# A change to a kernel

A Trainium2 kernel in raw Bass. Each change is traced through the code before it is run; then its result is given, and at the end why.

## The inputs

The reference program's inputs, by name, type and shape:

~~~text
L0_attn_x: float32 [2, 1024, 128]
L0_attn_Wq: float32 [128, 128]
L0_attn_Wk: float32 [128, 32]
L0_attn_Wv: float32 [128, 32]
L0_attn_Wo: float32 [128, 128]
L0_ffn_w_freq_real: float32 [128, 128]
L0_ffn_w_freq_imag: float32 [128, 128]
L0_ffn_bias: float32 [128]
L1_attn_W_qkv: float32 [128, 384]
L1_attn_W_out: float32 [128, 128]
L1_ffn_sim_matrix: float32 [128, 16]
L1_ffn_gates: float32 [16]
L1_ffn_q_proj: float32 [16, 128, 128]
L1_ffn_k_proj: float32 [16, 128, 128]
L1_ffn_v_proj: float32 [16, 128, 128]
L1_ffn_o_proj: float32 [16, 128, 128]
~~~

## The kernel

This version passes the check below. Parts that the changes do not touch are left out, as marked.

~~~python
from contextlib import ExitStack
import numpy as np
import concourse.bass as bass
from concourse import mybir
F32 = mybir.dt.float32
BF16 = mybir.dt.bfloat16
F32R = mybir.dt.float32r
ALU = mybir.AluOpType
ACT = mybir.ActivationFunctionType
AX_X = mybir.AxisListType.X
P = 128
D = 128
NB, S = 2, 1024
NT = NB * S // P
QUAD = 4
NQ = NT // QUAD
QN = QUAD * P
H, DH = 16, 8
G, HG = 4, 4
# ... lines 20 to 27 stand in the diff
K_MAX0 = N_BIAS + ROWS0
K_EXP0 = K_MAX0 + 2
STRIP = 32
NH = NB * H
NU = NH * KB
OW = S // 4
# ... lines 34 to 48 stand in the diff
def build(nc, x, wq, wk, wv, wo, w_re, w_im, bias, w_qkv, w_out, sim, gates, p_q, p_k, p_v, p_o,
          ident, c_cos, c_sin, c_nsin, slopes, kpos, rank, out):
    scale = float(DH) ** -0.5
# ... lines 52 to 59 stand in the diff
        def sem(name):
            return ctx.enter_context(nc.semaphore(name))
        ident_sb = sb("ident_sb", [P, P])
        ones = sb("ones", [P, P])
# ... lines 64 to 71 left out
        sim_sb, sim_n = sb("sim_sb", [P, E]), sb("sim_n", [P, E])
        gate_sb = sb("gate_sb", [P, E])
        share, bias_r = sb("share", [P, P], F32R), sb("bias_r", [P, D], F32R)
        rank_sb = sb("rank_sb", [P, E])
        half = sb("half", [P, NT])
        phalf = sb("phalf", [P, NT])
        xa = sb("xa", [P, NT, D])
# ... lines 79 to 88 stand in the diff
        rec0 = sb("rec0", [P, 2, H, 4])
        st = sb("st", [P, NQ, QUAD, 6])
# ... lines 91 to 95 left out
        def bank(n, count=1):
            return psum[n // 4][:, n % 4 * QN:(n % 4 + count) * QN]
        rt = [sb(f"rt{n}", [P, NT, E]) for n in range(6)]
# ... lines 99 to 106 left out
        mx_all = sb("mx_all", [P, 2, KB], F32, first_attention)
        mx_parts = sb("mx_parts", [P, 2, 2 * KB], F32R, first_attention)
# ... lines 109 to 118 stand in the diff
        attentions.close()
        k_stage = xb[:].rearrange("p t d -> p (t d)")[:, 0:S]
        slope_stage = xb[:].rearrange("p t d -> p (t d)")[:, S:S + H]
        w_hi = sb("w_hi", [P, E * (W3 + D)], F32R)
        w_lo = sb("w_lo", [P, E * (W3 + D)], F32R)
# ... lines 124 to 144 left out
        ld_c, ld_w1, ld_bias, ld_we = (sem(n) for n in ("ld_c", "ld_w1", "ld_bias", "ld_we"))
        w1_scaled, bias_step, bias_set = sem("w1_scaled"), sem("bias_step"), sem("bias_set")
        const_set = sem("const_set")
# ... lines 148 to 150 left out
        dve_step = sem("dve_step")
        xT_ps = [sem(f"xT_ps{n}") for n in range(2)]
# ... lines 153 to 162 stand in the diff
        first_in, first_rest_in = sem("first_in"), sem("first_rest_in")
        reps_in = [sem(f"reps_in{n}") for n in range(K_RING)]
        max0_ps, max0_done, mx_all_set = sem("max0_ps"), sem("max0_done"), sem("mx_all_set")
        mx_hi_set, mx_parts_set, mx_T_ps = sem("mx_hi_set"), sem("mx_parts_set"), sem("mx_T_ps")
        mrow0_set = sem("mrow0_set")
        mrow0_in = [sem(f"mrow0_in{n}") for n in range(2)]
# ... lines 169 to 179 stand in the diff
        ln_var = [sem(f"ln_var{n}") for n in range(3)]
        ln_std = [sem(f"ln_std{n}") for n in range(3)]
# ... lines 182 to 189 stand in the diff
        lg_ps, gate_exp, nrm_root = sem("lg_ps"), sem("gate_exp"), sem("nrm_root")
# ... lines 191 to 195 left out
        w_hi_set, w_lo_set, op_hi_set = sem("w_hi_set"), sem("w_lo_set"), sem("op_hi_set")
# ... lines 197 to 204 left out
        z_ps, w_set, fin_var, fin_std, fin_set = (
# ... lines 206 to 213 stand in the diff
            return bank(4 * b + (2 if f or part else 0), 2)
        def flip_bank(q):
            return bank(2 * q)
# ... lines 217 to 222 left out
        def weight_piece(ap, i):
            n, e = i // 4, i % 4 * WE
            if n == 3:
                return ap[:, E * W3 + e * D:E * W3 + (e + WE) * D].rearrange("p (e n) -> p e n", e=WE)
            return ap[:, 0:E * W3].rearrange("p (e n) -> p e n", e=E)[:, e:e + WE, n * D:(n + 1) * D]
# ... lines 228 to 238 stand in the diff
            xv = x.rearrange("b (t p) d -> p (b t) d", p=P)
            for q in range(NQ):
                sp.dma_start(xa[:, q * QUAD:(q + 1) * QUAD, :], xv[:, q * QUAD:(q + 1) * QUAD, :]).then_inc(ld_x[q], 16)
                if q == 0:
                    sp.dma_start(ident_sb[:], ident).then_inc(ld_c, 16)
                    sp.dma_start(w_qkv0[:, 0, :], wq).then_inc(ld_c, 16)
                    sp.dma_start(w_qkv0[:, 1, :].rearrange("p (r n) -> p r n", r=HG),
                                 wk.unsqueeze(1).broadcast_to([P, HG, G * DH])).then_inc(ld_c, 16)
                    sp.dma_start(w_qkv0[:, 2, 0:G * DH], wv).then_inc(ld_c, 16)
# ... lines 248 to 250 left out
            for dst, src in ((cos_sb, c_cos), (sin_sb, c_sin), (nsin_sb, c_nsin), (wre_sb, w_re), (wim_sb, w_im)):
                sp.dma_start(dst[:], src).then_inc(ld_dft, 16)
            def store_q0(q):
# ... lines 254 to 264 stand in the diff
                    r0 = STRIP * (strip + a) + N_BIAS
                    sp.dma_start(q0[r0:r0 + ROWS0, g * HG * QN:(g + 1) * HG * QN].bitcast(F32),
                                 dq0[:, :, b, a, g * HG:(g + 1) * HG].rearrange("i d h n -> (i d) (h n)")
                                 ).then_inc(landed[c % K_RING], 16)
                    sp.dma_start(k0[r0:r0 + ROWS0, (c % K_RING) * S:(c % K_RING + 1) * S].bitcast(F32),
                                 dk0[:, :, c, :].rearrange("i d n -> (i d) n")).then_inc(landed[c % K_RING], 16)
            def load_first():
                for a in range(2):
                    r0 = STRIP * a + N_BIAS
# ... lines 274 to 277 left out
                for a in range(2):
                    r0 = STRIP * a + N_BIAS
# ... lines 280 to 286 left out
            def store_max(j):
                h = j % H
                sp.wait_ge(mrow0_set, j + 1)
                for a in range(2):
                    row = STRIP * (2 + a) + K_MAX0
                    dst = q0[row:row + 2, h * QN:(h + 1) * QN].bitcast(F32)
# ... lines 293 to 323 stand in the diff
            sp.wait_ge(rows_set, 2)
# ... lines 325 to 331 left out
            for dst, src in ((wo_sb, wo), (w_qkv1, w_qkv), (wout_sb, w_out), (sim_sb, sim), (rank_sb, rank)):
                sp.dma_start(dst[:], src).then_inc(ld_w1, 16)
            sp.dma_start(bias_sb[:], bias.unsqueeze(0).broadcast_to([P, D])).then_inc(ld_bias, 16)
            sp.dma_start(gate_sb[:], gates.unsqueeze(0).broadcast_to([P, E])).then_inc(ld_bias, 16)
            stored0(1)
            def load_piece(i):
                p, e = (p_q, p_k, p_v, p_o)[i // 4], i % 4 * WE
                sp.dma_start(weight_piece(big, i), p[e:e + WE].rearrange("e c h -> c e h")).then_inc(ld_we, 16)
            for j in range(NH):
                store_max(j)
                c = j // HG + 1
                if j % HG == 0 and K_RING <= c < NS:
                    sp.wait_ge(s0_ps, HG * KB * (c - K_RING + 1))
                    load_scores(c)
                c = (j + 2) // HG + 1
# ... lines 347 to 377 stand in the diff
                    at = sp.snap(q * QUAD)
                    sp.wait_ge(fin_set, q + 3)
                    sp.dma_start(out_t[:, bass.ds(at, QUAD), :], y_out[:, u]).then_inc(stored[u], 16)
# ... lines 381 to 383 left out
        def _(pool):
            steps = [0]
            def fill(ap, value):
                pool.memset(ap, value).then_inc(const_set, 1)
                steps[0] += 1
                pool.wait_ge(const_set, steps[0])
# ... lines 390 to 395 left out
            pool.tensor_copy(k0[:].rearrange("p (r n) -> p r n", n=S),
                             k_stage.unsqueeze(1).broadcast_to([P, K_RING, S])).then_inc(rows_set, 1)
            def store_k0(q):
                b, c0 = q // 2, (q % 2) * QN
# ... lines 400 to 413 stand in the diff
            for q in range(2):
                store_k0(q)
            pool.tensor_copy(q0[:, HG * QN:].rearrange("p (h n) -> p h n", n=QN),
                             slope_stage[:, HG:].unsqueeze(2).broadcast_to([P, H - HG, QN])).then_inc(rest_set, 1)
# ... lines 418 to 435 left out
            def second_parts(first, last):
                for n in range(first, last):
                    at = slice(n * WC, (n + 1) * WC)
                    pool.wait_ge(w_hi_set, n + 1)
                    pool.tensor_tensor(w_lo[:, at], big[:, at], w_hi[:, at].bitcast(F32), ALU.subtract).then_inc(
                        w_lo_set, 1)
            for j in range(NH):
# ... lines 443 to 445 left out
                parts = mx_parts[:, j % 2, :].rearrange("p (a o i) -> p o a i", a=2, o=2)
                top = mx_all[:, j % 2, :].rearrange("p (a i) -> p a i", a=2)
                pool.tensor_scalar(parts[:, 0], top, -1.0, None, ALU.mult).then_inc(mx_hi_set, 1)
                pool.wait_ge(mx_hi_set, j + 1)
# ... lines 450 to 474 stand in the diff
            for q in range(NQ):
                root(2, q)
            second_parts(NWC // 2, 3 * NWC // 4)
            for b in range(NB):
                tiles = slice(b * KB, (b + 1) * KB)
                pool.wait_ge(nrm_ss[b], NQ // NB)
                pool.tensor_tensor(r1[0][:, tiles], r1[0][:, tiles], phalf[:, tiles], ALU.pow).then_inc(nrm_root, 1)
            second_parts(3 * NWC // 4, NWC)
            def op_second(t, a, u):
                pool.tensor_tensor(op_lo[:, a, u, :], xT[:, bass.ds(t * P, P)], op_hi[:, a, u, :].bitcast(F32),
                                   ALU.subtract).then_inc(xc_set, 1)
# ... lines 486 to 491 left out
            def k_second(t):
                pool.wait_ge(kq_sb, t + 4 + 1)
                pool.sem_inc(pool_step, 1)
                at = bass.ds(t * P, P)
# ... lines 496 to 567 left out
        def _(pe):
# ... lines 569 to 708 left out
            def qkv_products(q):
# ... lines 710 to 717 left out
                for t in range(QUAD):
                    for odd in range(2):
                        mm = pe.matmul(values[KSEG * odd:KSEG * (odd + 1), t * KSEG:(t + 1) * KSEG],
# ... lines 721 to 726 left out
            for n in range(-AHEAD, NU + 2):
# ... lines 728 to 750 left out
                elif k == 12:
# ... lines 752 to 757 stand in the diff
            ffn_products(1)
# ... lines 759 to 764 stand in the diff
            qkv_products(1)
            att_T(3)
# ... lines 767 to 787 stand in the diff
                    mm.then_inc(at_ps[1], 1)
                for q in range(NQ):
# ... lines 790 to 875 stand in the diff
                tiles_T(xb, q, bank(q)).then_inc(x3T_ps, 1)
            pe.wait_ge(sim_ready, 1)
            for t in range(NT):
                if t % KB == 0:
                    pe.wait_ge(x3T_sb, 2 * (t // KB) + 2)
                mm = pe.matmul(bank(7)[:, t * E:(t + 1) * E], xT[:, t * P:(t + 1) * P], sim_n[:], start=True, stop=True)
            mm.then_inc(lg_ps, 1)
            pe.wait_ge(w_lo_set, NWC)
# ... lines 884 to 888 left out
            def to_channels(pair, a):
                pe.wait_ge(tok_set, 2 * pair + 2)
                pe.wait_ge(kq_sb, 2 * pair + 2)
                for u in range(2):
                    for n in range(2):
                        mm = pe.transpose(bank(4 + a)[:, (2 * u + n) * P:(2 * u + n + 1) * P],
# ... lines 895 to 915 left out
            def scores(t, u):
                pe.wait_ge(q_set, t + 1)
                pe.wait_ge(p_set, t + 1)
                for i in range(2):
                    at = bass.ds(t // KB * S + i * QN, QN)
# ... lines 921 to 985 left out
        def _(act):
            def copy(dst, src):
                return act.activation(dst, src, ACT.Copy)
# ... lines 989 to 1032 left out
            def normalise(n, q, dst):
                act.wait_ge(ln_nb[n], q + 1)
                for t in range(QUAD):
                    ins = act.activation(dst[:, tile(q, t), :], res_bank(n, q)[:, t * D:(t + 1) * D], ACT.Identity,
                                         bias=nb[:, q, t:t + 1], scale=rstd[:, q, t:t + 1])
                ins.then_inc(ln_out[n], 1)
# ... lines 1039 to 1042 left out
            def x2_copy(q):
                act.wait_ge(xT_ps[1], q + 1)
                copy(xT[:, q * QN:(q + 1) * QN], flip_bank(q))
                if q >= 2:
                    act.wait_ge(qk_ps[1], q - 1)
                copy(xs[:, q % 2, :].rearrange("p (r two i) -> p r two i", two=2, i=16),
# ... lines 1049 to 1094 stand in the diff
                attT_copy(q, bank(q), at_ps[1], at_sb[1])
            def x3_copy(q):
                act.wait_ge(x3T_ps, q + 1)
                copy(xT[:].rearrange("p (t n) -> p t n", n=P)[:, tiles(q), :],
# ... lines 1099 to 1227 left out
        def _(dve):
            steps = [0]
            def link(ins):
                steps[0] += 1
                ins.then_inc(dve_step, 1)
                dve.wait_ge(dve_step, steps[0])
            dve.wait_ge(ld_c, 4 * 16)
            dve.tensor_scalar(w_qkv0[:, 0, :], w_qkv0[:, 0, :], scale, None, ALU.mult).then_inc(wq_scaled, 1)
            dve.wait_ge(ld_rows, 2 * 16)
            dve.tensor_copy(q0[:, 0:HG * QN].rearrange("p (h n) -> p h n", n=QN),
                            slope_stage[:, 0:HG].unsqueeze(2).broadcast_to([P, HG, QN])).then_inc(rows_set, 1)
            for q in range(NQ):
                dve.wait_ge(hi_set, q + 1)
                if q >= 2:
# ... lines 1242 to 1263 stand in the diff
                dve.wait_ge(max0_done, (j + 1) * KB)
                dve.reduce_max(mx_all[:, j % 2, :].rearrange("p (a i) -> p a i", a=2), mx2[:, j % 2], AX_X).then_inc(
                    mx_all_set, 1)
            for m in range(NU):
                j, i, kh = m // KB, m % KB // 2, m % 2
                dve.wait_ge(max0_ps, m + 1)
                dve.reduce_max(mx2[:, j % 2, :, i, kh], bank(2 * (m % 2), 2).rearrange("p (a n) -> p a n", a=2),
                               AX_X).then_inc(max0_done, 1)
                if m % KB == KB - 1:
                    head_max(j)
            def stats(n, q, ready):
                dve.wait_ge(ready, q + 1)
                for t in range(QUAD):
                    ins = dve.bn_stats(st[:, q, t, :], res_bank(n, q)[:, t * D:(t + 1) * D])
                link(ins)
                for t in range(QUAD):
                    ins = dve.bn_aggr(mv[:, q, t, :], st[:, q, t, :])
                link(ins)
                dve.tensor_scalar(ve[:, q, :], mv[:, q, :, 1], EPS, None, ALU.add).then_inc(ln_var[n], 1)
            def shift(n, q):
                dve.wait_ge(ln_std[n], q + 1)
                dve.scalar_tensor_tensor(out=nb[:, q, :], in0=mv[:, q, :, 0], scalar=-1.0, in1=rstd[:, q, :],
                                         op0=ALU.mult, op1=ALU.mult).then_inc(ln_nb[n], 1)
            def heads0(q, part):
                b, f = q // 2, q % 2
                at = slice(8 * part, 8 * part + 8)
                dve.wait_ge(ot0_ps, 2 * q + part + 1)
                o = half_banks(b, f, part).rearrange("p (h r c) -> p h r c", r=4, c=32)
                if b:
                    dve.wait_ge(ot0_read, 2 * f + part + 1)
                link(dve.reciprocal(rec0[:, f, at], o[:, :, :, DH]))
                dve.tensor_tensor(xT[:, q * QN:(q + 1) * QN].rearrange("p (r h d) -> p h r d", r=4, h=H)[:, at],
                                  o[:, :, :, 0:DH], rec0[:, f, at].unsqueeze(3).broadcast_to([P, 8, 4, DH]),
                                  ALU.mult).then_inc(ot0_read, 1)
# ... lines 1298 to 1303 left out
            def x2_copy(q):
                dve.wait_ge(xT_ps[1], q + 1)
                dve.tensor_copy(xT[:, q * QN:(q + 1) * QN], flip_bank(q))
                dve.tensor_copy(xs[:, q % 2, :].rearrange("p (r two i) -> p r two i", two=2, i=16),
                                kept(flip_bank(q), QN // 64)).then_inc(xT_sb[1], 1)
            def normalise(n, q, dst):
                dve.wait_ge(ln_nb[n], q + 1)
                for t in range(QUAD):
                    ins = dve.tensor_scalar(dst[:, tile(q, t), :], res_bank(n, q)[:, t * D:(t + 1) * D],
                                            rstd[:, q, t:t + 1], nb[:, q, t:t + 1], ALU.mult, ALU.add)
                ins.then_inc(ln_out[n], 1)
# ... lines 1315 to 1327 left out
            stats(1, 0, fm_ps)
            stats(0, 1, wo_ps[0])
# ... lines 1330 to 1372 stand in the diff
                dve.sem_inc(sim_root, 1)
                dve.wait_ge(gate_exp, 1)
                link(dve.tensor_scalar(gate_sb[:], gate_sb[:], 1.0, None, ALU.add))
                link(dve.reciprocal(gate_sb[:], gate_sb[:]))
            def sim_scale():
                dve.wait_ge(sim_root_done, 1)
                link(dve.tensor_scalar(sim_n[:], sim_n[:], 1e-12, None, ALU.max))
# ... lines 1380 to 1410 stand in the diff
                shift(2, q - 1)
            shift(2, NQ - 1)
            for q in range(NQ - 1):
                xq, sq = xb[:, tiles(q), :], xa[:, tiles(q), :]
                dve.wait_ge(ln_out[2], q + 1)
                link(dve.tensor_tensor(sq, xq, xq, ALU.mult))
                dve.reduce_sum(r1[0][:, tiles(q)], sq, AX_X).then_inc(nrm_ss[q // 2], 1)
# ... lines 1418 to 1587 left out
~~~

## The check

Each version is built for the chip and then run in the instruction-level simulator with its race detector on. The run must end, and the outputs must be finite and agree with the reference within bounds. A version can fail by a data race, a semaphore race, a deadlock, NaN or inf, wrong values, a read of memory that it has not written, or a refusal by the build. The simulator fills memory that was never written with NaN and refuses most reads of bytes that still belong to an earlier tile. The race detector takes semaphore waits and drains, with what follows from them, as order. Queue order serves between TensorE's matmuls and transposes, except in the row-tile case below; on another engine it does not order a compute instruction's write after an earlier compute instruction's read, whatever the distance. It also counts as data races, when nothing orders them, two engines on one PSUM bank and 32-partition quadrant, reads included; two matmuls from different row tiles of one tiling mode into one bank and quadrant; and two Pool instructions in which different Q7 cores both read or both write the same 16 partitions, the cores being counted from each operand's start partition. A wait on an engine's compute instruction covers its earlier compute instructions. Most reads of SBUF or PSUM bytes last written under another tensor's name are refused, padding included.

## Change 1, to the kernel above

~~~diff
--- before.py
+++ after.py
@@ -20,8 +20,6 @@
 NS = NB * G
 KB = S // P
 SEG, KSEG = 128, 64
-PARTS = 3
-ROWS = PARTS * PARTS * DH
 N_BIAS = 2
 PAIRS = 3
 ROWS0 = PAIRS * DH
@@ -34,15 +32,12 @@
 P_RING = 8
 K_RING = 2
 AHEAD = 14
-MAX_ROW = ROWS
-K_MAX = ROWS
-K_EXP = ROWS + 2
-RING = 4
-STEPS = KB * HG
+HALF = 64
+NK = QN // 2
+M_RING = 2
 E = 16
 EPS = 1e-5
 W3 = 3 * D
-K_STORES = (1, PARTS)
 WC, NWC = 1024, 8
 WE, PIECES = 4, 16
 YR = 4
@@ -52,8 +47,6 @@
     scale_moe = float(D) ** -0.5
     dq0 = nc.dram_tensor("q_parts_0", [PAIRS, DH, NB, 2, H, QN], F32).ap()
     dk0 = nc.dram_tensor("k_parts_0", [PAIRS, DH, NS, S], F32).ap()
-    dq1 = nc.dram_tensor("q_parts_1", [PARTS * DH, NH, S], BF16).ap()
-    dk1 = nc.dram_tensor("k_parts_1", [PARTS * DH, NH, S // 2], BF16).ap()
     with ExitStack() as ctx:
         def sb(name, shape, dt=F32, over=ctx):
             return over.enter_context(nc.sbuf_tensor(name, shape, dt))
@@ -79,10 +72,13 @@
         xb = sb("xb", [P, NT, D])
         xT = sb("xT", [P, NT * P])
         probs = sb("probs", [P, 2, HG * S])
-        o_seg = probs[:, 1, :]
+        p_seg = probs[:, 0, 0:2 * S].rearrange("p (u n) -> p u n", u=2)
+        pT_seg = probs[:, 0, 2 * S:4 * S].rearrange("p (u n) -> p u n", u=2)
+        qk = probs[:, 1, 0:NQ * (QN + NK)].rearrange("p (q n) -> p q n", q=NQ)
+        k_heads = probs[:, 1, NQ * (QN + NK):].rearrange("p (u n) -> p u n", u=M_RING)
         probs0 = probs[:].rearrange("p a (u n) -> p (a u) n", n=S)
-        mx = sb("mx", [P, STEPS])
-        mrow = sb("mrow", [STEPS, 2, P], BF16)
+        mx = sb("mx", [P, 2, H])
+        row_sums, strip = sb("row_sums", [P, H]), sb("strip", [P, 8])
         attT = sb("attT", [P, 2, QN])
         xs = sb("xs", [P, 2, QN // 2])
         rec = sb("rec", [P, 2, H])
@@ -109,10 +105,7 @@
         mrow0 = sb("mrow0", [2 * KB, 2, P], F32R, first_attention)
         first_attention.close()
         attentions = ExitStack()
-        q_rep = sb("q_rep", [P, RING * HG * S], BF16, attentions)
-        k_rep1 = sb("k_rep1", [P, RING * HG * S // 2], BF16, attentions)
-        qk_r = sb("qk_r", [P, 2 * QN], F32, attentions)
-        qk_p = sb("qk_p", [P, 2, PARTS, 2 * QN], BF16, attentions)
+        sb("weight_space", [P, 2 * E * (W3 + D)], F32, attentions)
         v_blk = sb("v_blk", [P, NT * 8 * 32], F32, attentions)
         v_all = v_blk[:, 0:NS * KB * 32]
         big = sb("big", [P, NS * S], F32, attentions)
@@ -153,10 +146,9 @@
         xT_sb = [sem(f"xT_sb{n}") for n in range(2)]
         qk_ps = [sem(f"qk_ps{n}") for n in range(2)]
         hi_set, lo_set = sem("hi_set"), sem("lo_set")
-        part_set = [sem("part1_hi"), sem("part1_mid"), sem("qk_split1")]
-        qk_split = part_set[2]
-        q_out = [[sem(f"q_out{n}_{odd}") for odd in range(2)] for n in range(2)]
-        k_out = [[sem(f"k_out{n}_{odd}") for odd in range(2)] for n in range(2)]
+        strip_set, qk_set, k_heads_set = sem("strip_set"), sem("qk_set"), sem("k_heads_set")
+        q_out = [sem(f"q_out{odd}") for odd in range(2)]
+        k_out = [sem(f"k_out{odd}") for odd in range(2)]
         v_ps = [sem(f"v_ps{n}") for n in range(2)]
         v_sb = [sem(f"v_sb{n}") for n in range(2)]
         repm_in = [sem(f"repm_in{n}") for n in range(K_RING)]
@@ -169,11 +161,9 @@
         s0_ps, s0_free, p0_free, o0_free = (
             sem(n) for n in ("s0_ps", "s0_free", "p0_free", "o0_free"))
         ot0_ps, ot0_read = sem("ot0_ps"), sem("ot0_read")
-        seg_max_ps, seg_max_done, seg_max_all = sem("seg_max_ps"), sem("seg_max_done"), sem("seg_max_all")
-        mrow_set, mrow_in = sem("mrow_set"), sem("mrow_in")
-        seg_s_ps, seg_s_free, seg_p_free, seg_o_free = (
-            sem(n) for n in ("seg_s_ps", "seg_s_free", "seg_p_free", "seg_o_free"))
-        ot_ps, ot_read = sem("ot_ps"), sem("ot_read")
+        seg_ps, seg_max_done, seg_less, seg_exp = sem("seg_ps"), sem("seg_max_done"), sem("seg_less"), sem("seg_exp")
+        seg_pT_ps, seg_pT_sb, seg_out_ps = sem("seg_pT_ps"), sem("seg_pT_sb"), sem("seg_out_ps")
+        ot_read = sem("ot_read")
         at_ps = [sem(f"at_ps{n}") for n in range(2)]
         at_sb = [sem(f"at_sb{n}") for n in range(2)]
         wo_ps = [sem(f"wo_ps{n}") for n in range(2)]
@@ -182,8 +172,6 @@
         ln_nb = [sem(f"ln_nb{n}") for n in range(3)]
         ln_out = [sem(f"ln_out{n}") for n in range(3)]
         ft_ps, ft_sb, fm_ps = sem("ft_ps"), sem("ft_sb"), sem("fm_ps")
-        qk_read = sem("qk_read")
-        rep1_in = [sem(f"rep1_in{n}") for n in range(RING)]
         x3T_ps, x3T_sb = sem("x3T_ps"), sem("x3T_sb")
         sim_sq, sim_ss, sim_root, sim_root_done, sim_ready = (
             sem(n) for n in ("sim_sq", "sim_ss", "sim_root", "sim_root_done", "sim_ready"))
@@ -206,8 +194,6 @@
             sem(n) for n in ("z_ps", "w_set", "fin_var", "fin_std", "fin_set"))
         stored = [sem(f"stored{n}") for n in range(2)]
         out_t = out.rearrange("b (t p) d -> p (b t) d", p=P)
-        words = mybir.dt.uint32
-        two_ones = 0x3F803F80
         def o_bank():
             return bank(7)
         def half_banks(b, f, part):
@@ -228,11 +214,12 @@
         def kept(ap, units):
             return bass.AP(ap.tensor, ap.offset, [list(ap.ap[0]), [2 * 32, units], [32 + 1, 2], [2, 16]])
         def parts0_stored(engine, q):
-            engine.wait_ge(q_out[0][q % 2], q // 2 * PAIRS * 16)
-            engine.wait_ge(k_out[0][q % 2], q // 2 * PAIRS * 16)
-        def parts1_stored(engine, q):
-            engine.wait_ge(q_out[1][q % 2], q // 2 * PARTS * 16)
-            engine.wait_ge(k_out[1][q % 2], q // 2 * PARTS * 16)
+            engine.wait_ge(q_out[q % 2], q // 2 * PAIRS * 16)
+            engine.wait_ge(k_out[q % 2], q // 2 * PAIRS * 16)
+        def seg_bank(t, n, count=1):
+            return bank((4 if t >= 6 and t % 2 else 0) + n, count)
+        def before(t):
+            return t - 1 if t <= 6 else t - 2
         block = ctx.enter_context(nc.Block())
         @block.sync
         def _(sp):
@@ -254,11 +241,11 @@
                 for i, (part, ready) in enumerate(((qk_hi, hi_set), (qk_hi, hi_set), (qk_lo, lo_set))):
                     sp.wait_ge(ready, q + 1)
                     sp.dma_start(dq0[i, :, q // 2, q % 2].rearrange("d h n -> h d n"),
-                                 part[:, q % 2, 0:QN].bitcast(F32)).then_inc(q_out[0][q % 2], 16)
+                                 part[:, q % 2, 0:QN].bitcast(F32)).then_inc(q_out[q % 2], 16)
             def stored0(b):
                 for odd in range(2):
-                    sp.wait_ge(q_out[0][odd], (b + 1) * PAIRS * 16)
-                    sp.wait_ge(k_out[0][odd], (b + 1) * PAIRS * 16)
+                    sp.wait_ge(q_out[odd], (b + 1) * PAIRS * 16)
+                    sp.wait_ge(k_out[odd], (b + 1) * PAIRS * 16)
             def load_group(c, strip, landed):
                 b, g = c // G, c % G
                 for a in range(2):
@@ -293,31 +280,6 @@
                     sp.dma_start(dst.rearrange("o (r n) -> o r n", n=P),
                                  mrow0[KB * a:KB * (a + 1), j % 2, :].bitcast(F32)
                                  ).then_inc(mrow0_in[j % 2], 16)
-            def store_q1(q):
-                b, c0 = q // 2, (q % 2) * QN
-                for i in range(PARTS):
-                    sp.wait_ge(part_set[i], q + 1)
-                    sp.dma_start(dq1[i * DH:(i + 1) * DH, b * H:(b + 1) * H, c0:c0 + QN].rearrange("d h n -> h d n"),
-                                 qk_p[:, q % 2, i, 0:QN]).then_inc(q_out[1][q % 2], 16)
-            def stored1(b):
-                for odd in range(2):
-                    sp.wait_ge(q_out[1][odd], (b + 1) * PARTS * 16)
-                    sp.wait_ge(k_out[1][odd], (b + 1) * PARTS * 16)
-            def load_rep(s):
-                slot, n = s % RING, S * HG // 2
-                sp.dma_start(q_rep[0:ROWS, slot * HG * S:(slot + 1) * HG * S],
-                             dq1[:, s * HG:(s + 1) * HG].rearrange("r h n -> r (h n)").unsqueeze(1).broadcast_to(
-                                 [PARTS * DH, PARTS, HG * S])).then_inc(rep1_in[slot], 16)
-                part = dk1[:, s * HG:(s + 1) * HG].rearrange("(j d) h n -> d j (h n)", j=PARTS)
-                for i in range(PARTS):
-                    r0 = i * PARTS * DH
-                    sp.dma_start(k_rep1[r0:r0 + PARTS * DH, slot * n:(slot + 1) * n], part).then_inc(rep1_in[slot], 16)
-            def load_mrow(s):
-                at = (s % RING) * (HG * S)
-                sp.wait_ge(mrow_set, s + 1)
-                for part in range(2):
-                    dst = q_rep[MAX_ROW + part:MAX_ROW + part + 1, at:at + HG * S]
-                    sp.dma_start(dst.rearrange("o (r n) -> o r n", n=P), mrow[:, part, :]).then_inc(mrow_in, 16)
             for q in range(2):
                 store_q0(q)
             stored0(0)
@@ -347,31 +309,9 @@
                 if j % HG == 2 and K_RING <= c < NS:
                     sp.wait_ge(max0_ps, HG * KB * (c - K_RING + 1))
                     load_maxima(c)
-            for q in range(2):
-                store_q1(q)
-            sp.wait_ge(const_set, 9)
-            sp.wait_ge(s0_ps, NU)
-            stored1(0)
-            for s in range(2):
-                load_rep(s)
-            for s in range(2, RING):
-                load_rep(s)
-            for q in range(2, NQ):
-                store_q1(q)
-            load_mrow(0)
-            load_mrow(1)
             sp.wait_ge(ot0_ps, 2 * NQ)
-            for i in range(RING):
+            for i in range(PIECES):
                 load_piece(i)
-            stored1(1)
-            for s in range(NS - RING):
-                sp.wait_ge(seg_s_ps, 2 * (s + 1))
-                load_rep(s + RING)
-                load_mrow(s + 2)
-                for i in range(3):
-                    load_piece(RING + 3 * s + i)
-            for s in range(NS - RING + 2, NS):
-                load_mrow(s)
             with sp.Fori(0, NQ // 2) as i:
                 for u in range(2):
                     q = 2 * i + u
@@ -400,14 +340,7 @@
                 for j, (part, ready) in enumerate(((qk_hi, hi_set), (qk_lo, lo_set), (qk_hi, hi_set))):
                     pool.wait_ge(ready, q + 1)
                     pool.dma_start(dk0[j, :, b * G:(b + 1) * G, c0:c0 + QN].rearrange("d g n -> g d n"),
-                                   part[0:G * DH, q % 2, QN:2 * QN].bitcast(F32)).then_inc(k_out[0][q % 2], 16)
-            def store_k1(q):
-                b, n = q // 2, QN // 2
-                c0 = (q % 2) * n
-                for j in range(PARTS):
-                    pool.wait_ge(part_set[j], q + 1)
-                    pool.dma_start(dk1[j * DH:(j + 1) * DH, b * H:(b + 1) * H, c0:c0 + n].rearrange("d h n -> h d n"),
-                                   qk_p[:, q % 2, j, QN:QN + n]).then_inc(k_out[1][q % 2], 16)
+                                   part[0:G * DH, q % 2, QN:2 * QN].bitcast(F32)).then_inc(k_out[q % 2], 16)
             def root(n, q):
                 pool.wait_ge(ln_var[n], q + 1)
                 pool.tensor_tensor(rstd[:, q, :], ve[:, q, :], half[:, 0:QUAD], ALU.pow).then_inc(ln_std[n], 1)
@@ -450,25 +383,32 @@
                 pool.tensor_tensor(parts[:, 1], top, parts[:, 0].bitcast(F32), ALU.add).then_inc(mx_parts_set, 1)
                 if j == 2:
                     layer1_constants()
+            def head_keys(t):
+                q, at = t // QUAD, QN + t % QUAD * KSEG
+                if t == 0:
+                    pool.wait_ge(strip_set, 1)
+                pool.wait_ge(qk_set, q + 1)
+                if t >= M_RING:
+                    pool.wait_ge(seg_ps, t - M_RING + 1)
+                pool.tensor_tensor(k_heads[:, t % M_RING, :].rearrange("p (h k) -> p h k", h=8),
+                                   qk[:, q, at:at + KSEG].unsqueeze(1).broadcast_to([P, 8, KSEG]),
+                                   strip[:].unsqueeze(2).broadcast_to([P, 8, KSEG]), ALU.mult).then_inc(k_heads_set, 1)
             root(0, 0)
             root(1, 0)
             root(0, 1)
             pool.wait_ge(ln_std[0], 2)
-            pool.wait_ge(s0_ps, NU)
-            pool.wait_ge(max0_done, NU)
-            fill(k_rep1[64:96, :].bitcast(words), two_ones)
-            root(1, 1)
-            store_k1(0)
-            root(0, 2)
-            pool.wait_ge(ln_std[0], 3)
             pool.wait_ge(p0_free, NU)
             blocks(0, NS * KB)
-            store_k1(1)
+            head_keys(0)
+            root(1, 1)
+            head_keys(1)
+            root(0, 2)
             root(0, 3)
             root(1, 2)
+            head_keys(2)
             root(1, 3)
-            store_k1(2)
-            store_k1(3)
+            for t in range(3, NT):
+                head_keys(t)
             pool.wait_ge(sim_root, 1)
             pool.tensor_tensor(sim_n[:], sim_n[:], phalf[:, 0:E], ALU.pow).then_inc(sim_root_done, 1)
             second_parts(0, NWC // 2)
@@ -752,6 +692,40 @@
                     wo_products(1)
                 elif k == 15:
                     x2_T(0)
+            def seg_scores(t):
+                q, at = t // QUAD, t % QUAD * P
+                pe.wait_ge(k_heads_set, t + 1)
+                pe.wait_ge(v_sb[1], q + 1)
+                if t == 7:
+                    pe.wait_ge(sim_root, 1)
+                if t:
+                    pe.wait_ge(seg_less, before(t) + 1)
+                for half in range(2):
+                    rows = slice(HALF * half, HALF * half + HALF)
+                    mm = pe.matmul(seg_bank(t, half), qk[rows, q, at:at + P], k_heads[rows, t % M_RING, :],
+                                   start=True, stop=True)
+                mm.then_inc(seg_ps, 1)
+            def seg_T(t, half):
+                pe.wait_ge(seg_exp, t + 1)
+                pe.wait_ge(qk_set, NQ if t >= 7 else 2)
+                pe.wait_ge(v_sb[1], NQ if t >= 7 else 2)
+                if half or t:
+                    pe.wait_ge(seg_pT_sb, 2 * t + 1 if half else 2 * before(t) + 2)
+                for n in range(QUAD):
+                    at = (QUAD * half + n) * P
+                    mm = pe.transpose(seg_bank(t, 2)[:, n * P:(n + 1) * P], p_seg[:, t % 2, at:at + P], ident_sb[:])
+                mm.then_inc(seg_pT_ps, 1)
+            def seg_out(t):
+                pe.wait_ge(seg_pT_sb, 2 * t + 2)
+                if t:
+                    pe.wait_ge(ot_read, before(t) + 1)
+                for pair in range(8):
+                    mm = pe.matmul(seg_bank(t, 3)[:, pair * 32:(pair + 1) * 32], pT_seg[:, t % 2, pair * P:(pair + 1) * P],
+                                   vblk(t, pair), start=True, stop=True)
+                mm.then_inc(seg_out_ps, 1)
+            def vblk(g, pair):
+                at = ((g + KB) % NT * 8 + pair) * 32
+                return v_blk[:, at:at + 32]
             qkv_products(0)
             ffn_T(1)
             heads_T(1, 0, 0, 8)
@@ -759,6 +733,7 @@
             heads_T(1, 0, 8, 16)
             att_T(2)
             wo_products(2)
+            seg_scores(0)
             heads_T(1, 1, 0, 8)
             x2_T(1)
             heads_T(1, 1, 8, 16)
@@ -767,21 +742,39 @@
             ffn_T(2)
             wo_products(3)
             ffn_products(2)
+            seg_T(0, 0)
+            seg_scores(1)
+            seg_T(0, 1)
             ffn_T(3)
             x2_T(2)
+            seg_out(0)
             ffn_products(3)
+            seg_T(1, 0)
+            seg_scores(2)
+            seg_T(1, 1)
             qkv_products(2)
+            seg_out(1)
             x2_T(3)
+            seg_T(2, 0)
+            seg_scores(3)
+            seg_T(2, 1)
+            seg_out(2)
             qkv_products(3)
-            def heads_tile(t, source):
-                if t >= 8:
-                    pe.wait_ge(ot_read, t - 7)
-                for g in range(G):
-                    mm = pe.transpose(bank(t % 8)[:, g * P:(g + 1) * P], source(t, g), ident_sb[:])
-                mm.then_inc(ot_ps, 1)
+            pe.wait_ge(sim_sq, 1)
+            pe.wait_ge(qk_set, 3)
+            pe.matmul(flip_bank(2)[:, 0:E], ones[:], rt[0][:, 0, :], start=True, stop=True).then_inc(sim_ss, 1)
+            for t in range(3, NT):
+                ahead = t + 1 if t < 6 else t + 2
+                seg_T(t, 0)
+                if ahead < NT:
+                    seg_scores(ahead)
+                seg_T(t, 1)
+                seg_out(t)
+                if t == 5:
+                    seg_scores(7)
             def project(w):
                 for q in range(NQ):
-                    pe.wait_ge(ot_read, min(NT, max(4 * q + 4, 9 + q)))
+                    pe.wait_ge(ot_read, NT)
                     for t in range(QUAD):
                         mm = pe.transpose(bank(q)[:, t * P:(t + 1) * P], xT[:, (q * QUAD + t) * D:(q * QUAD + t + 1) * D],
                                           ident_sb[:])
@@ -790,86 +783,6 @@
                     add_rows(bank(4 + q), xa[:, tiles(q), :])
                     pe.wait_ge(at_sb[1], q + 1)
                     quad_products(bank(4 + q), attT[:, q % 2, :], w).then_inc(wo_ps[1], 1)
-            def seg_max(s, h):
-                slot = s % RING
-                n = s * (HG + 2) + h
-                if n >= 2:
-                    pe.wait_ge(seg_max_done, n - (h > 0))
-                for g in range(KB):
-                    mm = pe.matmul(bank(h % 2)[:, g * KSEG:(g + 1) * KSEG],
-                                   q_rep[0:K_MAX, slot * HG * S + h * S + g * SEG:slot * HG * S + h * S + (g + 1) * SEG],
-                                   k_rep1[0:K_MAX, (slot * HG + h) * S // 2 + g * KSEG:
-                                          (slot * HG + h) * S // 2 + (g + 1) * KSEG], start=True, stop=True)
-                mm.then_inc(seg_max_ps, 1)
-            def seg_rows(s):
-                pe.wait_ge(seg_max_all, s + 1)
-                pe.transpose(bank(0)[0:STEPS, 0:P], mx[:], ident_sb[:]).then_inc(seg_max_ps, 2)
-            def seg_scores(s, f):
-                slot = s % RING
-                pe.wait_ge(mrow_in, 32 * (s + 1))
-                if s:
-                    pe.wait_ge(seg_s_free, 2 * s - 1 + f)
-                for g in range(4 * f, 4 * f + 4):
-                    for h in range(HG):
-                        c = (g % 4) * 2 * SEG + (h // 2) * SEG
-                        mm = pe.matmul(bank(2 + 2 * f, 2)[KSEG * (h % 2):KSEG * (h % 2 + 1), c:c + SEG],
-                                       k_rep1[0:K_EXP, (slot * HG + h) * S // 2 + g * KSEG:
-                                              (slot * HG + h) * S // 2 + (g + 1) * KSEG],
-                                       q_rep[0:K_EXP, slot * HG * S + h * S + g * SEG:
-                                             slot * HG * S + h * S + (g + 1) * SEG],
-                                       start=True, stop=True, tile_position=(0, KSEG * (h % 2)))
-                mm.then_inc(seg_s_ps, 1)
-            def seg_out(s):
-                b, g4 = s // G, s % G
-                pe.wait_ge(seg_s_free, 2 * s + 2)
-                if s >= 2:
-                    pe.wait_ge(seg_o_free, s - 1)
-                for g in range(KB):
-                    for pr in range(2):
-                        j = (g % 2) * 2 + pr
-                        mm = pe.matmul(bank(6 + s % 2)[32 * j:32 * j + 32, (g // 2) * SEG:(g // 2 + 1) * SEG],
-                                       vblk(b * KB + g, g4 * 2 + pr),
-                                       probs[:, 0, (s % 2) * 2 * S + g * 2 * SEG + pr * SEG:
-                                             (s % 2) * 2 * S + g * 2 * SEG + (pr + 1) * SEG],
-                                       start=True, stop=True, tile_position=(0, 32 * j))
-                mm.then_inc(seg_p_free, 1)
-            def vblk(g, pair):
-                at = ((g + KB) % NT * 8 + pair) * 32
-                return v_blk[:, at:at + 32]
-            def rep1_wait(s):
-                pe.wait_ge(rep1_in[s % RING], (1 + PARTS) * 16 * (s // RING + 1))
-            pe.wait_ge(v_sb[1], NQ)
-            pe.wait_ge(qk_read, NQ)
-            pe.wait_ge(sim_sq, 1)
-            pe.matmul(bank(6)[:, 0:E], ones[:], rt[0][:, 0, :], start=True, stop=True).then_inc(sim_ss, 1)
-            for s in range(2):
-                rep1_wait(s)
-                for h in range(HG):
-                    seg_max(s, h)
-                seg_rows(s)
-            pe.wait_ge(sim_root, 1)
-            for s in range(NS):
-                more = s + 2 < NS
-                seg_scores(s, 0)
-                if more:
-                    rep1_wait(s + 2)
-                    seg_max(s + 2, 0)
-                    seg_max(s + 2, 1)
-                seg_scores(s, 1)
-                if more:
-                    seg_max(s + 2, 2)
-                    seg_max(s + 2, 3)
-                if s:
-                    seg_out(s - 1)
-                if more:
-                    seg_rows(s + 2)
-            seg_out(NS - 1)
-            def seg_heads(t, g):
-                s = t // KB * G + g
-                return o_seg[:, s * 512 + (t % KB // 2) * P:s * 512 + (t % KB // 2 + 1) * P]
-            pe.wait_ge(seg_o_free, NS)
-            for t in range(NT):
-                heads_tile(t, seg_heads)
             project(wout_sb)
             for q in range(NQ):
                 pe.wait_ge(ln_out[2], q + 1)
@@ -1049,46 +962,59 @@
                      kept(flip_bank(q), QN // 64)).then_inc(xT_sb[1], 1)
             def qkv1(q):
                 act.wait_ge(qk_ps[1], q + 1)
-                act.wait_ge(const_set, 8 if q < 2 else 12)
+                act.wait_ge(const_set, 8 if q < 2 else 11)
                 g0 = (q * QUAD + KB) % NT
                 vb = v_blk[:].rearrange("p (g r c) -> p g r c", g=NT, r=8)[:, g0:g0 + QUAD]
                 vp = res_bank(1, q)[:, QN // 2:QN].rearrange("p (g r d) -> p g r d", g=QUAD, r=8)
                 copy(vb[0:KSEG, :, :, 0:DH], vp[0:KSEG])
                 copy(vb[KSEG:P, :, :, 16:16 + DH], vp[KSEG:P]).then_inc(v_sb[1], 1)
-                if q >= 2:
-                    parts1_stored(act, q)
-                copy(qk_p[:, q % 2, 0, 0:QN + QN // 2], bank(2 * q, 2)[:, 0:QN + QN // 2]).then_inc(part_set[0], 1)
+                copy(qk[:, q, :], bank(2 * q, 2)[:, 0:QN + NK]).then_inc(qk_set, 1)
+            def seg_exp_of(t):
+                act.wait_ge(seg_less, t + 1)
+                act.activation(p_seg[:, t % 2, :], p_seg[:, t % 2, :], ACT.Exp).then_inc(seg_exp, 1)
+            def seg_T_copy(t, half):
+                act.wait_ge(seg_pT_ps, 2 * t + half + 1)
+                if t >= 2:
+                    act.wait_ge(seg_out_ps, t - 1)
+                copy(pT_seg[:, t % 2, half * QN:(half + 1) * QN], seg_bank(t, 2)).then_inc(seg_pT_sb, 1)
             normalise(0, 1, xb)
             qkv1(0)
             ft_copy(1)
             at_copy(2)
             normalise(1, 1, xa)
             x2_copy(1)
+            seg_exp_of(0)
+            normalise(0, 2, xb)
             qkv1(1)
-            normalise(0, 2, xb)
             at_copy(3)
             ft_copy(2)
+            seg_T_copy(0, 0)
             normalise(0, 3, xb)
+            seg_T_copy(0, 1)
             normalise(1, 2, xa)
             ft_copy(3)
             x2_copy(2)
+            seg_exp_of(1)
+            seg_T_copy(1, 0)
+            seg_T_copy(1, 1)
             normalise(1, 3, xa)
             qkv1(2)
             x2_copy(3)
+            seg_exp_of(2)
+            seg_T_copy(2, 0)
+            seg_T_copy(2, 1)
             qkv1(3)
             act.wait_ge(ld_bias, 32)
             act.activation(gate_sb[:], gate_sb[:], ACT.Exp, scale=-1.0).then_inc(gate_exp, 1)
-            for s in range(NS):
-                for f in range(2):
-                    act.wait_ge(seg_s_ps, 2 * s + f + 1)
-                    if s >= 2 and f == 0:
-                        act.wait_ge(seg_p_free, s - 1)
-                    act.activation(probs[:, 0, (s % 2) * 2 * S + f * S:(s % 2) * 2 * S + (f + 1) * S],
-                                   bank(2 + 2 * f, 2), ACT.Exp).then_inc(seg_s_free, 1)
-            act.wait_ge(ld_we, PIECES * 16)
-            act.wait_ge(seg_p_free, NS)
-            for n in range(NWC):
-                copy(w_hi[:, n * WC:(n + 1) * WC], big[:, n * WC:(n + 1) * WC]).then_inc(w_hi_set, 1)
+            for t in range(3, NT):
+                seg_exp_of(t)
+                for half in range(2):
+                    seg_T_copy(t, half)
+                if t == KB:
+                    act.wait_ge(ld_we, PIECES * 16)
+                if t >= KB:
+                    n = t - KB
+                    copy(w_hi[:, n * WC:(n + 1) * WC], big[:, n * WC:(n + 1) * WC]).then_inc(w_hi_set, 1)
             for q in range(NQ):
                 if q >= 2:
                     act.wait_ge(wo_ps[1], q - 1)
@@ -1242,22 +1168,13 @@
                     parts0_stored(dve, q)
                 dve.tensor_tensor(qk_lo[:, q % 2, :], bank(2 + 2 * (q % 2), 2), qk_hi[:, q % 2, :].bitcast(F32),
                                   ALU.subtract).then_inc(lo_set, 1)
-            def split(q):
-                n = QN + QN // 2
-                source = bank(2 * q, 2)[:, 0:n]
-                parts = [qk_p[:, q % 2, i, 0:n] for i in range(PARTS)]
-                dve.wait_ge(part_set[0], q + 1)
-                link(dve.tensor_tensor(qk_r[:, 0:n], source, parts[0], ALU.subtract))
-                dve.sem_inc(qk_read, 1)
-                link(dve.tensor_copy(parts[1], qk_r[:, 0:n]))
-                dve.sem_inc(part_set[1], 1)
-                link(dve.tensor_tensor(parts[2], qk_r[:, 0:n], parts[1], ALU.subtract))
-                dve.sem_inc(qk_split, 1)
             dve.wait_ge(dft_a, 1)
             dve.tensor_scalar(a_re[:], bank(0)[:, 0:P], 1.0 / D, None, ALU.mult).then_inc(dft_a_sb, 1)
             dve.tensor_scalar(a_im[:], bank(1)[:, 0:P], 1.0 / D, None, ALU.mult).then_inc(dft_a_sb, 1)
             dve.wait_ge(dft_m, 1)
             dve.tensor_tensor(m_sb[:], bank(0)[:, 0:P], ident_sb[:], ALU.add).then_inc(dft_m_sb, 1)
+            link(dve.reduce_sum(row_sums[:], ident_sb[:].rearrange("p (h d) -> p h d", d=DH), AX_X))
+            dve.tensor_tensor(strip[:], row_sums[:, 0:8], row_sums[:, 8:16], ALU.add).then_inc(strip_set, 1)
             def head_max(j):
                 if j >= 2:
                     dve.wait_ge(mx_parts_set, j - 1)
@@ -1330,43 +1247,24 @@
             shift(1, 0)
             normalise(1, 0, xa)
             shift(0, 1)
-            x2_copy(0)
-            heads0(2, 0)
-            stats(1, 1, fm_ps)
-            heads0(2, 1)
-            shift(1, 1)
-            split(0)
-            stats(0, 2, wo_ps[0])
-            heads0(3, 0)
-            shift(0, 2)
-            heads0(3, 1)
-            split(1)
-            stats(0, 3, wo_ps[0])
-            shift(0, 3)
-            stats(1, 2, fm_ps)
-            shift(1, 2)
-            stats(1, 3, fm_ps)
-            shift(1, 3)
-            split(2)
-            split(3)
-            def seg_max(s):
-                for h in range(HG):
-                    n = s * (HG + 2) + h
-                    dve.wait_ge(seg_max_ps, n + 1)
-                    dve.reduce_max(mx[:, h * KB:(h + 1) * KB], bank(h % 2).rearrange("p (g k) -> p g k", g=KB),
-                                   AX_X).then_inc(seg_max_done, 1)
-                dve.wait_ge(seg_max_done, s * (HG + 2) + HG)
-                dve.sem_inc(seg_max_all, 1)
-                n = s * (HG + 2) + HG
-                dve.wait_ge(seg_max_ps, n + 2)
-                if s:
-                    dve.wait_ge(mrow_in, 32 * s)
-                dve.tensor_scalar(mrow[:, 0, :], bank(0)[0:STEPS, 0:P], -1.0, None, ALU.mult).then_inc(seg_max_done, 1)
-                dve.wait_ge(seg_max_done, n + 1)
-                dve.scalar_tensor_tensor(out=mrow[:, 1, :], in0=bank(0)[0:STEPS, 0:P], scalar=-1.0, in1=mrow[:, 0, :],
-                                         op0=ALU.mult, op1=ALU.subtract).then_inc(seg_max_done, 1)
-                dve.wait_ge(seg_max_done, n + 2)
-                dve.sem_inc(mrow_set, 1)
+            def seg_less_max(t):
+                scores = seg_bank(t, 0, 2).rearrange("p (h k) -> p h k", h=H)
+                dve.wait_ge(seg_ps, t + 1)
+                dve.reduce_max(mx[:, t % 2, :], scores, AX_X).then_inc(seg_max_done, 1)
+                dve.wait_ge(seg_max_done, t + 1)
+                if t >= 2:
+                    dve.wait_ge(seg_pT_ps, 2 * (t - 1))
+                dve.tensor_tensor(p_seg[:, t % 2, :].rearrange("p (h k) -> p h k", h=H), scores,
+                                  mx[:, t % 2, :].unsqueeze(2).broadcast_to([P, H, KSEG]), ALU.subtract).then_inc(
+                    seg_less, 1)
+            def seg_o(t):
+                o = seg_bank(t, 3)[:, 0:8 * 32].rearrange("p (r two c) -> p r two c", two=2, c=16)
+                r = rec[:, t % 2, :].rearrange("p (r two) -> p r two", two=2)
+                dve.wait_ge(seg_out_ps, t + 1)
+                link(dve.reciprocal(r, o[:, :, :, DH]))
+                dve.tensor_tensor(xT[:, t * D:(t + 1) * D].rearrange("p (r two d) -> p r two d", two=2, d=DH),
+                                  o[:, :, :, 0:DH], r.unsqueeze(3).broadcast_to([P, 8, 2, DH]), ALU.mult).then_inc(
+                    ot_read, 1)
             def sim_norms():
                 dve.wait_ge(sim_ss, 1)
                 link(dve.tensor_copy(sim_n[:], bank(6)[:, 0:E]))
@@ -1380,31 +1278,35 @@
                 link(dve.reciprocal(sim_n[:], sim_n[:]))
                 link(dve.tensor_tensor(sim_n[:], sim_sb[:], sim_n[:], ALU.mult))
                 dve.sem_inc(sim_ready, 1)
-            def seg_o(s):
-                dve.wait_ge(seg_p_free, s + 1)
-                dve.tensor_copy(o_seg[:, s * 512:(s + 1) * 512], bank(6 + s % 2)).then_inc(seg_o_free, 1)
-            seg_max(0)
+            x2_copy(0)
+            heads0(2, 0)
+            stats(1, 1, fm_ps)
+            heads0(2, 1)
+            shift(1, 1)
+            stats(0, 2, wo_ps[0])
+            seg_less_max(0)
+            shift(0, 2)
+            heads0(3, 0)
+            heads0(3, 1)
+            stats(0, 3, wo_ps[0])
+            shift(0, 3)
+            stats(1, 2, fm_ps)
+            shift(1, 2)
+            seg_less_max(1)
+            seg_o(0)
+            stats(1, 3, fm_ps)
+            shift(1, 3)
+            seg_less_max(2)
+            seg_o(1)
+            seg_less_max(3)
+            seg_o(2)
             sim_norms()
-            seg_max(1)
-            for s in range(NS):
-                if s + 2 < NS:
-                    seg_max(s + 2)
-                if s:
-                    seg_o(s - 1)
-                if s == 1:
+            for t in range(4, NT):
+                seg_less_max(t)
+                seg_o(t - 1)
+                if t == KB:
                     sim_scale()
-            seg_o(NS - 1)
-            def view1(t):
-                sp = t % 2
-                b = bank(t % 8).rearrange("p (g s h c) -> p g s h c", g=G, s=2, h=4)[:, :, sp]
-                return b[:, :, :, 0:DH], b[:, :, :, DH], rec[:, t % 2, :].rearrange("p (g h) -> p g h", g=G)
-            for t in range(NT):
-                dve.wait_ge(ot_ps, t + 1)
-                o, total, r = view1(t)
-                link(dve.reciprocal(r, total))
-                a = xT[:, t * D:(t + 1) * D]
-                dve.tensor_tensor(a.rearrange("p (g h d) -> p g h d", g=G, h=4), o,
-                                  r.unsqueeze(3).broadcast_to([P, G, 4, DH]), ALU.mult).then_inc(ot_read, 1)
+            seg_o(NT - 1)
             stats(2, 0, wo_ps[1])
             for q in range(1, NQ):
                 stats(2, q, wo_ps[1])
~~~

### Trace

1. The diff, hunk by hunk.
- Constants: `PARTS`, `ROWS`, `RING`, `STEPS` go; `HALF=64`, `NK=256`, `M_RING=2` come.
- DRAM: `dq1`, `dk1` go.
- SBUF views: `p_seg`, `pT_seg` in `probs[:,0]`; `qk`, `k_heads` in `probs[:,1]`; new `mx`, `row_sums`, `strip`.
- Allocation: `q_rep`, `k_rep1`, `qk_r`, `qk_p` become `weight_space`.
- Semaphores: the part, rep and mrow sets go; `seg_*`, `strip_set`, `qk_set`, `k_heads_set` come.
- Helpers: `seg_bank`, `before`.
- SP: layer 1 stores and loads removed; all 16 pieces load after `ot0_ps`.
- Pool: the `k_rep1` fill and `store_k1` go; `head_keys` comes.
- PE: `seg_scores`, `seg_T`, `seg_out` interleaved; the sim matmul goes to `flip_bank(2)`; `project` waits `ot_read` at `NT`.
- ACT: `qkv1` copies to `qk`; exponentials, transposed copies and weight copies interleaved.
- DVE: `strip` built; `split` gone; `seg_less_max`, `seg_o` added; `sim_norms` kept and moved.

2. Space and shapes. The removed tensors hold 32768 + 16384 + 4096 + 12288 = 65536 bytes a partition; `weight_space` holds 2·16·512·4 = 65536. So `w_hi` and `w_lo` still fit below `v_blk`. In `probs[:,1]`, `qk` takes 4·768 = 3072 elements and `k_heads` the other 1024 of 4096.

3. Is `const_set` still reachable at 11? The passing code waited for 8, one fill of `k_rep1` made 9, and `blocks(0, NS * KB)` reached 12. With that fill gone the end is 11, which `8 if q < 2 else 11` expects. The SP wait on 9 went with its buffer.

4. Who writes `strip`? DVE sums `ident_sb` rows in groups of eight after `ld_c`, links, and adds the two halves, so `strip[p,h]` is 1 where `p//8 % 8 == h`. Pool waits `strip_set` once at t = 0. Rows 0..63 therefore give heads 0..7 and rows 64..127 heads 8..15, matching `seg_bank(t, half)`.

5. Row tiles: the two K=64 matmuls start at partitions 0 and 64. Could they share a bank? Half 0 goes to bank 0 and half 1 to bank 1, or to 4 and 5, so no shared bank and quadrant.

6. Rings. PE issues `seg_scores` 0,1,2,3, then 4,5,6,7 (7 at the end of the t = 5 trip), then 8 at t = 6 up to 15 at t = 13. The order is monotone. `head_keys(t)` waits `seg_ps` at t−1, hence tile t−2 has read the slot. t = 8 uses banks 0-3 with `before(8)` = 6, the last even tile there; t = 7 uses banks 4-7 for the first time. Slot reuse of `pT_seg` waits `seg_out_ps` at t−1, and of `p_seg` waits `seg_pT_ps` at 2(t−1). These hold.

7. First entry into banks 0-3. `seg_scores(0)` waits `k_heads_set` 1, which follows `qk_set` 1, which is the last ACT read of banks 0 and 1. `seg_T(0,0)` waits `qk_set` 2 and `v_sb[1]` 2, freeing banks 2 and 3. `seg_T(7,0)` waits 4 of each before bank 6.

8. `probs` reuse. `qkv1(0)` writes `qk` after `qk_ps[1]`, which PE raises after its whole layer 0 loop; a wait on an engine's compute instruction covers its earlier compute instructions, so the earlier product reads are done. What else might view `probs` in the left-out lines is not visible.

9. Deadlock walk. ACT `seg_exp_of(0)` needs DVE `seg_less_max(0)`, placed after `stats(0, 2, ...)`; PE issues `wo_products(2)` just before `seg_scores(0)`, and its `at_copy(2)` is earlier on ACT. Pool `head_keys(2)` needs `seg_ps` 1. ACT `seg_T_copy(1, 0)` comes before `normalise(1, 3, xa)`, and PE's `seg_T(1, 0)` precedes `x2_T(3)`. `seg_out(2)` precedes `qkv_products(3)`, and ACT reaches `qkv1(3)` after `seg_T_copy(2, 1)`. No cycle shows.

10. The sim norm. The old PE line wrote `bank(6)[:, 0:E]`. The new one is `pe.matmul(flip_bank(2)[:, 0:E], ones[:], rt[0][:, 0, :], ...).then_inc(sim_ss, 1)`, and `flip_bank(q)` returns `bank(2 * q)`, so it writes bank 4. The wait `qk_set` 3 fits that: `qkv1(2)` has left banks 4 and 5. Does the reader follow? DVE still has `dve.wait_ge(sim_ss, 1)` and then `dve.tensor_copy(sim_n[:], bank(6)[:, 0:E])`. It does not: it reads bank 6.

11. What is in bank 6 then? `qkv_products(3)` precedes the sim matmul on PE and fills banks 6 and 7; `copy(qk[:, q, :], bank(2 * q, 2)[:, 0:QN + NK])` with q = 3 reads bank 6 on ACT. Is that ACT read ordered with DVE's read? From ACT to DVE: `sim_ss` carries `qk_set` 3, which is `qkv1(2)`; `seg_o(2)` carries `seg_pT_sb` 6, which is `seg_T_copy(2, 1)`, still before `qkv1(3)`; `gate_exp` is waited for only in `sim_norms`, after the copy. From DVE to ACT: `qkv1(3)` waits `qk_ps[1]` at 4, `const_set` 11, and nothing that follows the DVE copy. The two reads are unordered on all 128 partitions of bank 6. The Trainium skill's PSUM page says ScalarE and VectorE on one bank and quadrant collide even when both read, and colliding readers mostly get wrong data.

12. Independently of timing, `sim_n` receives 16 query values in place of the sums of squares, so the gating norms come out wrong, and a negative one under Pool's `pow` could give NaN. Bank 6 was written, so this is not an unwritten read.

13. The remaining places. `sim_root` guards `seg_scores(7)` against bank 4, which no one reads for the norm. `ld_we` is waited for at its full 256. SP loads into `big` after `ot0_ps` 2·NQ, and ACT writes `w_hi` after `ld_we`, so both follow layer 0's head transposes on PE. `project` waits all `ot_read`, which covers banks 0-7.

14. Weighing. The bank mismatch is certain: PE writes bank 4 and DVE reads bank 6. It produces an unordered ACT and DVE access on one bank and quadrant, which the race detector counts whatever the schedule, and which is met before outputs can be compared. Wrong values or NaN would come later. The forecast is a data race on PSUM bank 6 between `sim_norms` and `qkv1(3)`.

Verdict before the run: it fails with a data race (chance of passing: 3 in 100).

### Result

The version failed with a data race.

~~~text
PsumBankConflict: PSUM bank conflict (core 0): DVE READ(ps_hi) and the earlier Activation READ(ps_hi) both use PSUM bank 6, partitions 0-31, and nothing orders them: the earlier instruction is Activation instruction #645 and engine DVE is only synchronized with Activation instructions through #642.
Prior Instruction I-7523 : ACT Activation out=[dt.float32@probs_set+6400:[[8192, 128], [1, 768]]] in=[dt.float32@ps_hi_set+1024:[[2048, 128], [1, 768]], 0, 1, 0] func=ActivationFunctionType.Copy  update:S[qk_set]++1
Current Instruction I-9042 : DVE TensorCopy wait:S[sim_ss]>=1 out=[dt.float32@sim_n_set:[[16, 128], [1, 16]]] in=[dt.float32@ps_hi_set+1024:[[2048, 128], [1, 16]]]  update:S[dve_step]++1
~~~

## Trying a fix

Step 10 found it: DVE I-9042 still copies `bank(6)[:, 0:E]`, unordered with ACT I-7523, `qkv1(3)`. The reader must follow to `flip_bank(2)`. Separately, `sim_scale` at `t == KB` blocks DVE on `sim_root_done`, while Pool's `head_keys(15)` needs scores of tile 13; it belongs after the loop.

~~~diff
--- before.py
+++ after.py
@@ -1268,5 +1268,5 @@
             def sim_norms():
                 dve.wait_ge(sim_ss, 1)
-                link(dve.tensor_copy(sim_n[:], bank(6)[:, 0:E]))
+                link(dve.tensor_copy(sim_n[:], flip_bank(2)[:, 0:E]))
                 dve.sem_inc(sim_root, 1)
                 dve.wait_ge(gate_exp, 1)
@@ -1305,7 +1305,6 @@
                 seg_less_max(t)
                 seg_o(t - 1)
-                if t == KB:
-                    sim_scale()
             seg_o(NT - 1)
+            sim_scale()
             stats(2, 0, wo_ps[1])
             for q in range(1, NQ):
~~~

Bank 4 is written after `qk_set` 3, read after `sim_ss`, and reused by `seg_scores(7)` only after `sim_root`. With `sim_scale` last, DVE supplies `seg_less` 12, tile 13 is scored, Pool leaves `head_keys(15)` and raises `sim_root_done`; `sim_ready` is needed only after `project`. No count or space changes. What remains is an overlap in left-out lines or a race the first stop hid, which weighs less than the closed faults. Chance of passing: 86 in 100.

The patched version passed the check.

The run confirms that both edits together pass; it was not run on a chip. They cure the bank fault, the reader now naming the bank that PE writes. No run shows the deadlock or tests the move of `sim_scale` alone, and by the code Pool stops earlier, at `head_keys(13)`. The move gives up overlapping `sim_scale` with later tiles; Pool's `pow` could instead go inside its `head_keys` loop, after `head_keys(5)`.

## Why change 1 failed

The rule is the checker's and the PSUM page's: two engines on one bank and quadrant need an order, reads included. Before the change both sides of the sim sums used `bank(6)`, and `split(3)` on DVE had waited for `part_set[0]` at 4. A chip would be harmed: the page reports an error, and even without a collision `sim_n` would take the wrong bank.

The trace in hindsight. The forecast was right; steps 10 and 11 decided it.

Step 9 is false: "No cycle shows". DVE at t = 8 waits for `sim_root_done`, which Pool gives only after `head_keys(15)`. With `seg_less` at 9, PE stops in `seg_T(9, 0)` with `seg_ps` at 11; `head_keys(13)` needs 12. That deadlock was not run, since the race came first. The patched version lacks it: `sim_scale` follows `seg_o(NT - 1)`, so DVE finishes the ring before it waits for Pool.

Step 3's count through `blocks` and step 8's other views of `probs` rested on left-out lines. Step 12's wrong values were not run; the patched version reads the right bank.

To carry over. When a change moves a matmul's output to another PSUM bank, check that its reader names the same bank, and which engine's reads the waits cover. When a producer is left behind a ring loop, run that ring until its consumer's wait.
